# A change to a kernel

A Trainium2 kernel in raw Bass. Each change is traced through the code before it is run; then its result is given, and at the end why.

## The inputs

From the reference program:

~~~python
kernel_name = 'mk_seq_postln_d1_jaxref_r8_1ed4a5'
~~~

The reference program's inputs, by name, type and shape:

~~~text
L0_attn_u: float32 [32, 256, 128]
L0_attn_a_params: float32 [64]
L0_attn_B_w: float32 [128, 128]
L0_attn_C_w: float32 [128, 128]
L0_attn_D: float32 [128]
L0_ffn_router_w: float32 [128, 8]
L0_ffn_router_b: float32 [8]
L0_ffn_sw1: float32 [128, 256]
L0_ffn_sb1: float32 [256]
L0_ffn_sw2: float32 [256, 128]
L0_ffn_sb2: float32 [128]
L0_ffn_rw1: float32 [8, 128, 256]
L0_ffn_rb1: float32 [8, 256]
L0_ffn_rw2: float32 [8, 256, 128]
L0_ffn_rb2: float32 [8, 128]
~~~

## The kernel

This version passes the check below. Parts that the changes do not touch are left out, as marked.

~~~python
from contextlib import ExitStack
from itertools import islice
import numpy as np
import concourse.bass as bass
from concourse import mybir
F32 = mybir.dt.float32
F32R = mybir.dt.float32r
BF16 = mybir.dt.bfloat16
I32 = mybir.dt.int32
U32 = mybir.dt.uint32
ALU = mybir.AluOpType
ACT = mybir.ActivationFunctionType
AX = mybir.AxisListType.X
P = 128
SEQ = 256
NSEQ = 32
GT = 512
NG = NSEQ * SEQ // GT
TPG = GT // P
SPG = GT // SEQ
E = 8
EBITS = 3
K = 2
BLK = 256
NBLK = NG * GT * K // BLK + E
CAP = NG * GT + BLK
NULLS = NBLK - NG * GT * K // BLK
ROW = P + 2
NU = NG * GT // BLK
DEPTH = 4
UNITS_BETWEEN = 4
EARLY = NU // 2
HB = 2
HID = HB * P
B2 = 2 * HID + HB * P
B1 = B2 + P
WROW = B1 + HB
PT = 2 * TPG
QG = 4
QT = QG * TPG
SMALL, BIG = 8, 6 + E + 1
W_DONE = 4
TAB = 10 + 8 * 5
ROUTE_HALF = 9
MOMENTS, RSQRT, ROUTE, SLOT = 3, 11, 15, 2
EPS = 1e-5
PEEL = 8
LAST = 14
def shape_constants():
    n = np.arange(P)
    p = np.arange(P)
    k = np.where(p <= 64, p, p - 64)
    im = p > 64
    edge = (p == 0) | (p == 64)
    ang = 2 * np.pi * np.outer(n, k) / P
    cos, sin = np.cos(ang), np.sin(ang)
    sin[:, edge] = 0
    to_basis = np.where(im, -sin, cos)
    to_turned = np.where(im, -cos, -sin)
    to_turned[:, edge] = 0
    m = np.where(edge, 1.0, 2.0)
    from_basis = np.where(im, -sin, cos) * m / P
    from_turned = np.where(im, -cos, -sin) * m / P
    from_turned[:, edge] = 0
    omega = np.zeros((P, P))
    omega[:63] = -2 * np.sin(2 * np.pi * np.outer(np.arange(1, 64), k) / P)
    omega[:, edge] = 0
    key = np.tile(E - np.arange(E), (P, 1))
    row01 = np.zeros((P, 2))
    row01[0, 0] = row01[1, 1] = 1
    before = np.triu(np.ones((P, P)), 1)
    start = np.tile(np.arange(E) * CAP, (P, 1))
    blocks = np.tile(np.arange(NBLK), (P, 1))
    meta = np.zeros((P, NG * TPG, K, 2))
    meta[..., 1] = ((np.arange(NG * TPG)[None, :] * P + n[:, None]) * K)[..., None] + np.arange(K)
    parts = {"to_basis": to_basis, "to_turned": to_turned, "from_basis": from_basis, "from_turned": from_turned,
             "ident": np.eye(P), "omega": omega, "before": before, "key": key, "row01": row01, "start": start,
             "blocks": blocks, "meta": meta.reshape(P, -1)}
    where, at = {}, 0
    for name, part in parts.items():
        where[name] = (at, at + part.shape[1])
        at += part.shape[1]
    consts = np.concatenate(list(parts.values()), axis=1).astype(np.float32)
    pads = np.zeros(((E + NULLS) * BLK, ROW), np.float32)
    pads[:, P + 1] = NG * GT * K + np.arange(len(pads))
    return consts, pads, where
def build(nc, consts, pads, u, a_params, B_w, C_w, D, router_w, router_b, sw1, sb1, sw2, sb2, rw1, rb1, rw2, rb2, out):
    where = shape_constants()[2]
    NCONST = where["meta"][0]
    x_d = u.rearrange("b s d -> (b s) d").rearrange("(g t p) d -> g p t d", p=P, t=TPG)
    out_d = out.rearrange("b s d -> (b s) d").rearrange("(g t p) d -> g p t d", p=P, t=TPG)
    xs_d = nc.dram_tensor("slot_rows", (E * CAP + NULLS * BLK + 1, ROW), F32).ap()
    ys_d = nc.dram_tensor("results", (NG * GT * K + (E + NULLS) * BLK, P), F32).ap()
    y_d = ys_d[0:NG * GT * K, :].rearrange("(g t p k) d -> g p t (k d)", p=P, t=TPG, k=K)
    with ExitStack() as ctx:
        def sb(name, shape, dt=F32):
            return ctx.enter_context(nc.sbuf_tensor(name, shape, dt))
        def sem(name):
            return ctx.enter_context(nc.semaphore(name))
        def sems(name, n=2):
            return [sem(f"{name}{i}") for i in range(n)]
        bank = [ctx.enter_context(nc.psum_tensor(f"bank{i}", [P, 512], F32)) for i in range(8)]
        ps_xT, ps_b1, ps_b2, ps_x1T, ps_lg, ps_rank = bank[0], bank[1], bank[2], bank[3], bank[4], bank[7]
        ps_r = [bank[5], bank[6]]
        ps_t, ps_h, ps_y, ps_sh, ps_sy = bank[0:2], bank[2:4], (bank[4], bank[7]), bank[6], bank[5]
        cst = sb("cst", [P, NCONST])
        def const(name):
            return cst[:, where[name][0]:where[name][1]]
        ident = const("ident")
        row0, row1 = const("row01")[:, 0:1], const("row01")[:, 1:2]
        bw = sb("bw", [P, P])
        cw = sb("cw", [P, P])
        cwT = sb("cwT", [P, P])
        apar = sb("apar", [64, 1])
        dcol = sb("dcol", [P, 1])
        rw = sb("rw", [P, E])
        rw_hi = sb("rw_hi", [P, E], F32R)
        rw_lo = sb("rw_lo", [P, E], F32R)
        rbias = sb("rbias", [P, E])
# ... lines 120 to 127 left out
        tmpT = sb("tmpT", [P, 2, SEQ // 2])
        before = sb("before", [P, P], BF16)
        allones = sb("allones", [P, P], BF16)
        wall = sb("wall", [P, E + 1, WROW])
        wshared = sb("wshared", [P, WROW], F32R)
        xg = [sb(f"xg{i}", [P, TPG, P]) for i in range(2)]
# ... lines 134 to 176 left out
        wb = [sb(f"wb{i}", [P, WROW], F32R)[:, :] for i in range(DEPTH)]
        xt_hi = [xr_hi[i][:, 0:BLK] for i in range(2)]
        xt_lo = [xr_lo[i][:, 0:BLK] for i in range(2)]
        hid = [hh[i][:, 0, :].rearrange("p (b n) -> p b n", b=HB) for i in range(2)]
# ... lines 181 to 183 left out
        wrow = pay[0][:, :, :, :].rearrange("p t k c -> p (t k c)")[:, 0:NBLK * 4].rearrange("p (n j c) -> p n j c", j=2, c=2)
        yb = [(x1_hi, x1_lo)[g // (NG // 2)][:, bass.ts(g % (NG // 2), TPG * K * P)].bitcast(F32)
              .rearrange("p (t k d) -> p t k d", k=K, d=P) for g in range(NG)]
        total = [X1[:, g * TPG:(g + 1) * TPG, :] for g in range(NG)]
        st2 = [cosT[:, i * QT * 6:(i + 1) * QT * 6].rearrange("p (t c) -> p t c", c=6) for i in range(2)]
        mt2 = sinT[:, 0:3 * QT].rearrange("p (c t) -> p c t", c=3)
        rsq2 = sinT[:, 3 * QT:6 * QT].rearrange("p (c t) -> p c t", c=3)
        mean2, veps2 = sinT[:, 6 * QT:7 * QT], sinT[:, 7 * QT:8 * QT]
        rstd2 = [sb(f"rstd2_{i}", [P, QT]) for i in range(2)]
        nbias2 = [sb(f"nbias2_{i}", [P, QT]) for i in range(2)]
        small_in, w_in, null_in = sem("small_in"), sem("w_in"), sem("null_in")
        x_in, x1_kept, hi_kept, lo_kept = sems("x_in"), sems("x1_kept"), sems("hi_kept"), sems("lo_kept")
        scattered = sems("scattered")
        set_pe, set_act, set_dve, w_parts, tab = (
            sem(n) for n in ("set_pe", "set_act", "set_dve", "w_parts", "tab"))
        xT_ps, uT_sb, b_ps, z_sb, run_sb, rot_sb, r_ps = (
            sem(n) for n in ("xT_ps", "uT_sb", "b_ps", "z_sb", "run_sb", "rot_sb", "r_ps"))
        stats, moment, rsqrt, rstd_sb, x1_sb, x1T_ps, hi_sb, lo_sb = (
            sem(n) for n in ("stats", "moment", "rsqrt", "rstd_sb", "x1_sb", "x1T_ps", "hi_sb", "lo_sb"))
        lg_ps, lg_sb, lmax, lgs_sb, ex_sb, route, rank_ps, rank_sb, slot_step, slot_sb, pay_sb = (
            sem(n) for n in ("lg_ps", "lg_sb", "lmax", "lgs_sb", "ex_sb", "route", "rank_ps", "rank_sb",
                             "slot_step", "slot_sb", "pay_sb"))
        table, pads_in, shared_in = sem("table"), sem("pads_in"), sem("shared_in")
        xs_in, wb_in = sems("xs_in", DEPTH), sems("wb_in", DEPTH)
        xsT_ps, xt_hi_sb, xt_lo_sb, h_ps, h_sb, y_ps, y_sb, wrow_sb = (
            sem(n) for n in ("xsT_ps", "xt_hi_sb", "xt_lo_sb", "h_ps", "h_sb", "y_ps", "y_sb", "wrow_sb"))
        y_out = sems("y_out", DEPTH)
        yb_sb, sh_ps, sh_sb, sy_ps, xb_sb, sum_sb = (sem(n) for n in ("yb_sb", "sh_ps", "sh_sb", "sy_ps", "xb_sb", "sum_sb"))
        yb_in = sems("yb_in", NG)
        ysum_sb, total_sb, stats2, moment2, rsqrt2, norm2, out_sb, out_done = (
            sem(n) for n in ("ysum_sb", "total_sb", "stats2", "moment2", "rsqrt2", "norm2", "out_sb", "out_done"))
        keep_go, fetch_go, scatter_go, put_go = (sem(n) for n in ("keep_go", "fetch_go", "scatter_go", "put_go"))
        block = ctx.enter_context(nc.Block())
        def pipeline(eng, step, end=NG + 6):
            for i in range(-1, PEEL):
                step(i, i % 2)
            with eng.Fori(PEEL, LAST - 1, 2) as i:
                step(i, 0)
                step(i + 1, 1)
            for i in range(LAST, end):
                step(i, i % 2)
        def is_first(g, n=1):
            return isinstance(g, int) and g < n
        def group(i, lag):
            g = i - lag
            return g if not isinstance(g, int) or 0 <= g < NG else None
        def reused(eng, s, g, depth, each=1):
            if not is_first(g, depth):
                eng.wait_ge(s, (g - (depth - 1)) * each)
        def slot_count(g, v, depth=2):
            return (g - v) * (16 // depth) + 16
        def free_slot(eng, s, g, v, each=1, depth=2):
            if not is_first(g, depth):
                eng.wait_ge(s, slot_count(g - depth, v, depth) * each)
        def tile(a, n):
            return a[:, bass.ds(n, 1), :].rearrange("p o d -> p (o d)")
        def w1_part(w, low, b):
            return w[:, low * HID + b * P:low * HID + (b + 1) * P]
        def w2_block(w, b):
            return w[:, 2 * HID + b * P:2 * HID + (b + 1) * P].bitcast(F32)
        def bias2(w):
            return w[:, B2:B2 + P].bitcast(F32).unsqueeze(1).to_broadcast([P, BLK // P, P])
        def bias1(w, b):
            return w[:, B1 + b:B1 + b + 1].bitcast(F32)
        def blocks(eng, step):
            for n in range(DEPTH):
                step(n, n, EARLY)
            with eng.Fori(1, NU - EARLY) as k:
                for q in range(DEPTH):
                    step(k * DEPTH + q, q, k + EARLY)
            for n in range(DEPTH * (NU - EARLY), NBLK):
                step(n, n % DEPTH, None)
        def block_word(eng, n):
            return eng.value_load(btab[0:1, bass.ds(n, 1)], min_val=0, max_val=((E * CAP + (NULLS - 1) * BLK) << EBITS) + E - 1)
        def fetch_rows(eng, word, n, q):
            reused(eng, xsT_ps, n, DEPTH)
            reused(eng, wrow_sb, n, DEPTH)
            eng.sem_inc(fetch_go, 1)
            eng.dma_start(xs[q], xs_d[bass.ds(word >> EBITS, BLK), :].rearrange("(j p) c -> p j c", p=P)).then_inc(xs_in[q], 16)
        def early_units(eng, unit, first, last):
            with eng.Fori(first, last - 1, 2) as s:
                unit(s, 0)
                unit(s + 1, 1)
        @block.sync
        def _(sp):
# ... lines 269 to 276 left out
            for g in range(2):
                sp.dma_start(xg[g][:, :, :], x_d[g]).then_inc(x_in[g], 16)
            big = [(wall[:, 0:E, HID:2 * HID], rw1.rearrange("e d h -> d e h")), (wall[:, E, HID:2 * HID], sw1),
                   (b1r[0:E * HB, :], rb1.rearrange("e (b h) -> (e b) h", b=HB)),
                   (b1r[E * HB:, :], sb1.rearrange("(b h) -> b h", b=HB)),
                   (wall[:, 0:E, B2:B2 + P], rb2.partition_broadcast(P)), (wall[:, E, B2:B2 + P], sb2.partition_broadcast(P))]
            for e in range(E + 1):
                src = sw2 if e == E else rw2[e]
# ... lines 285 to 287 left out
            for dst, src in big:
                sp.dma_start(dst, src).then_inc(w_in, 16)
            sp.dma_start(xs_d[E * CAP:E * CAP + NULLS * BLK, :], pads[E * BLK:, :]).then_inc(null_in, 16)
            def step(i, v):
                g = group(i, -2)
                if g is not None and not is_first(g, 2):
                    sp.wait_ge(xT_ps, g - 1)
                    sp.dma_start(xg[v][:, :, :], x_d[bass.ds(g, 1)].rearrange("o p t d -> (o p) t d")).then_inc(x_in[v], 16)
                g = group(i, 2)
                if g is not None:
                    sp.wait_ge(x1_sb, g + 1)
                    if isinstance(g, int) and g == PEEL - 3:
                        sp.wait_ge(set_pe, 4)
                    sp.dma_start(X1[:, bass.ds(g * TPG, TPG), :], x1b[v][:, :, :]).then_inc(x1_kept[v], 16)
                g = group(i, 3)
                if g is not None:
                    w = 1 - v
                    sp.wait_ge(hi_sb, g + 1)
                    sp.dma_start(x1_hi[:, bass.ds(g * GT, GT)].bitcast(F32), xr_hi[w][:, :].bitcast(F32)).then_inc(hi_kept[w], 16)
                    sp.wait_ge(lo_sb, g + 1)
                    sp.sem_inc(keep_go, 1)
                    sp.dma_start(x1_lo[:, bass.ds(g * GT, GT)].bitcast(F32), xr_lo[w][:, :].bitcast(F32)).then_inc(lo_kept[w], 16)
            pipeline(sp, step)
            sp.wait_ge(w_parts, W_DONE)
            sp.dma_start(wshared[:, :].bitcast(F32), wall[:, E, :]).then_inc(shared_in, 16)
            sp.wait_ge(table, 1)
            for e in range(E):
                at = sp.value_load(pad_at[0:1, e:e + 1], min_val=e * CAP, max_val=(e + 1) * CAP - BLK)
                sp.dma_start(xs_d[bass.ds(at, BLK), :], pads[e * BLK:(e + 1) * BLK, :]).then_inc(pads_in, 16)
            for v in range(2):
                sp.wait_ge(scattered[v], TPG * K * NG * 8)
            sp.wait_ge(pads_in, E * 16)
            sp.wait_ge(null_in, 16)
            sp.wait_ge(table, 2)
            def fetch(n, q, s):
                word = block_word(sp, n)
                if q % 2 == 0 or is_first(n, DEPTH):
                    fetch_rows(sp, word, n, q)
                reused(sp, yb_sb, n, DEPTH)
                sp.sem_inc(fetch_go, 1)
                sp.dma_start(wb[q].bitcast(F32), wall[:, bass.ds(word & (E - 1), 1), :].rearrange("p o c -> p (o c)")).then_inc(wb_in[q], 16)
            blocks(sp, fetch)
            for q in range(DEPTH):
                sp.wait_ge(y_out[q], 2 * NBLK * 16 // DEPTH)
            for g in range(NG):
                sp.dma_start(yb[g].rearrange("p t k d -> p t (k d)"), y_d[g]).then_inc(yb_in[g], 16)
            for g in range(NG):
                sp.wait_ge(out_sb, g + 1)
                sp.dma_start(out_d[g], total[g]).then_inc(out_done, 16)
            sp.wait_ge(out_done, NG * 16)
        @block.tensor
        def _(pe):
            mm = pe.matmul
            pe.wait_ge(small_in, SMALL * 16)
            mm(ps_b1[:, 0:1], const("omega")[0:63, :], apar[0:63, :], start=True, stop=True).then_inc(set_pe, 1)
            mm(ps_b2[:, 0:P], bw[:, :], const("to_basis"), start=True, stop=True)
            mm(ps_b2[:, P:2 * P], bw[:, :], const("to_turned"), start=True, stop=True)
            pe.transpose(ps_b2[:, 2 * P:3 * P], cw[:, :], ident).then_inc(set_pe, 1)
            pe.wait_ge(set_act, 1)
            mm(ps_x1T[:, 0:P], const("from_basis"), cwT[:, :], start=True, stop=True)
            mm(ps_x1T[:, P:2 * P], const("from_turned"), cwT[:, :], start=True, stop=True).then_inc(set_pe, 1)
            pe.wait_ge(w_in, BIG * 16)
            pe.transpose(ps_lg[:, 0:(E + 1) * HB], b1r[:, :], ident[0:(E + 1) * HB, 0:(E + 1) * HB]).then_inc(set_pe, 1)
            def step(i, v):
                w = 1 - v
                g = group(i, 0)
                if g is not None:
                    pe.wait_ge(uT_sb, g + 1)
                    if is_first(g):
                        pe.wait_ge(set_act, 2)
                        pe.wait_ge(tab, 2)
                    reused(pe, z_sb, g, 1)
                    mm(ps_b1[:, :], g1T[:, :], uT[v][:, :], start=True, stop=True)
                    mm(ps_b2[:, :], g2T[:, :], uT[v][:, :], start=True, stop=True).then_inc(b_ps, 1)
# ... lines 362 to 407 left out
                if g is not None:
# ... lines 409 to 413 left out
                    for t in range(TPG):
                        last = pe.transpose(ps_x1T[:, t * P:(t + 1) * P], x1b[v][:, t, :], ident)
                    last.then_inc(x1T_ps, 1)
            pipeline(pe, step)
# ... lines 418 to 422 left out
            pe.wait_ge(shared_in, 16)
            def split3(o, w, b, xh, xl):
                mm(o, w1_part(w, 0, b), xh, start=True, stop=False)
                mm(o, w1_part(w, 1, b), xh, start=False, stop=False)
                return mm(o, w1_part(w, 0, b), xl, start=False, stop=True)
            def second(ps, h, w):
                for j in range(BLK // P):
                    o = ps[:, j * P:(j + 1) * P]
                    for b in range(HB):
                        last = mm(o, h[:, b, j * P:(j + 1) * P], w2_block(w, b), start=b == 0, stop=b == HB - 1)
                return last
            def turn(n, q):
                pe.wait_ge(xs_in[q], slot_count(n, q, DEPTH))
                reused(pe, xt_hi_sb, n, 2)
                reused(pe, xt_lo_sb, n, 2)
                for j in range(2):
                    last = pe.transpose(ps_t[q % 2][:, j * P:(j + 1) * P], xs[q][:, j, 0:P], ident)
                last.then_inc(xsT_ps, 1)
            def first_layer(n, q):
                v = q % 2
                pe.wait_ge(wb_in[q], slot_count(n, q, DEPTH))
                pe.wait_ge(xt_hi_sb, n + 1)
                pe.wait_ge(xt_lo_sb, n + 1)
                reused(pe, h_sb, n, 2)
                for b in range(HB):
                    last = split3(ps_h[v][:, b * BLK:(b + 1) * BLK], wb[q], b, xt_hi[v], xt_lo[v])
                last.then_inc(h_ps, 1)
            def second_layer(n, q):
                pe.wait_ge(h_sb, n + 1)
                reused(pe, y_sb, n, 2)
                second(ps_y[q % 2], hid[q % 2], wb[q]).then_inc(y_ps, 1)
            def shared_first(s):
                reused(pe, sh_sb, s, 1)
                c = bass.ds(s * BLK, BLK)
                for b in range(HB):
                    last = split3(ps_sh[:, b * BLK:(b + 1) * BLK], wshared[:, :], b, x1_hi[:, c], x1_lo[:, c])
                last.then_inc(sh_ps, 1)
            def shared_second(s, v=0):
                pe.wait_ge(sh_sb, s + 1)
                reused(pe, sum_sb, s, 1)
                second(ps_sy, hid_s[v], wshared[:, :]).then_inc(sy_ps, 1)
            def early(s, v):
                shared_first(s)
                shared_second(s - 1, 1 - v)
            def step(n, q, s):
                if not isinstance(n, int) or n + 1 < NBLK:
                    turn(n + 1, (q + 1) % DEPTH)
                first_layer(n, q)
                if not is_first(n):
                    second_layer(n - 1, (q - 1) % DEPTH)
                if s is not None and q == 0:
                    shared_first(s)
                if s is not None and q == 2:
                    shared_second(s)
            shared_first(0)
            shared_first(1)
            shared_second(0)
            early_units(pe, early, 2, EARLY)
            shared_second(EARLY - 1, 1)
            pe.wait_ge(lg_sb, NG)
            pe.wait_ge(rank_sb, NG)
            turn(0, 0)
            blocks(pe, step)
            second_layer(NBLK - 1, (NBLK - 1) % DEPTH)
        @block.gpsimd
        def _(pool):
            pool.wait_ge(small_in, SMALL * 16)
            pool.tensor_copy(rw_hi[:, :], rw[:, :]).then_inc(w_parts, 1)
            pool.wait_ge(w_parts, 1)
            pool.tensor_tensor(rw_lo[:, :], rw[:, :], rw_hi[:, :].bitcast(F32), ALU.subtract).then_inc(w_parts, 1)
            pool.wait_ge(w_in, BIG * 16)
            pool.tensor_copy(wall[:, :, 0:HID].bitcast(F32R), wall[:, :, HID:2 * HID]).then_inc(w_parts, 1)
            pool.wait_ge(w_parts, 3)
            lo = wall[:, :, HID:2 * HID]
            pool.tensor_tensor(lo.bitcast(F32R), lo, wall[:, :, 0:HID], ALU.subtract).then_inc(w_parts, 1)
            def scatter(g, v):
                pool.wait_ge(pay_sb, g + 1)
                pool.sem_inc(scatter_go, 1)
                for t in range(TPG):
                    for k in range(K):
                        pool.indirect_dma_start(xs_d, bass.IndirectOffsetOnAxis(ap=sidx[v][:, t, k:k + 1], axis=0),
                                                pay[v][:, t, k, :], None).then_inc(scattered[v], 16)
            with pool.Fori(0, NG - 1, 2) as g:
                scatter(g, 0)
                scatter(g + 1, 1)
            def put(n, q):
                pool.wait_ge(y_sb, n + 1)
                pool.sem_inc(put_go, 1)
                for j in range(2):
                    pool.indirect_dma_start(ys_d, bass.IndirectOffsetOnAxis(ap=yidx[q][:, j:j + 1], axis=0),
                                            yo[q][:, j, :], None).then_inc(y_out[q], 16)
            with pool.Fori(0, NBLK // DEPTH) as k:
                for q in range(DEPTH):
                    put(k * DEPTH + q, q)
            pool.wait_ge(sum_sb, NU)
            for g in range(NG):
                pool.wait_ge(yb_in[g], 16)
                pool.tensor_tensor(total[g], total[g], yb[g][:, :, 0, :], ALU.add).then_inc(ysum_sb, 1)
        @block.scalar
        def _(act):
            act.wait_ge(set_pe, 2)
            act.copy(cwT[:, :], ps_b2[:, 2 * P:3 * P]).then_inc(set_act, 1)
            act.copy(g1T[:, :], ps_b2[:, 0:P])
            act.copy(g2T[:, :], ps_b2[:, P:2 * P]).then_inc(set_act, 1)
            act.wait_ge(set_pe, 3)
            act.copy(m1T[:, :], ps_x1T[:, 0:P])
            act.copy(m2T[:, :], ps_x1T[:, P:2 * P]).then_inc(set_act, 1)
            act.wait_ge(set_pe, 4)
            act.copy(wall[:, :, B1:B1 + HB], ps_lg[:, 0:(E + 1) * HB].rearrange("p (e b) -> p e b", b=HB)).then_inc(set_act, 1)
            def step(i, v):
                w = 1 - v
                g = group(i, -1)
                if g is not None:
                    act.wait_ge(xT_ps, g + 1)
                    reused(act, r_ps, g, 2)
                    act.copy(uT[w][:, :], ps_xT[:, :]).then_inc(uT_sb, 1)
                g = group(i, 2)
                if g is not None:
                    act.wait_ge(x1T_ps, g + 1)
                    reused(act, lg_ps, g, 2)
                    free_slot(act, hi_kept[v], g, v)
                    act.copy(xr_hi[v][:, :], ps_x1T[:, :]).then_inc(hi_sb, 1)
                g = group(i, 6)
                if g is not None:
                    act.wait_ge(slot_sb, g + (2 - v))
                    act.wait_ge(x1_kept[v], slot_count(g, v))
                    free_slot(act, scattered[v], g, v, TPG * K)
                    c = bass.ds(g * TPG, TPG)
                    act.copy(pay[v][:, :, :, 0:P], X1[:, c, :].unsqueeze(2).to_broadcast([P, TPG, K, P]))
                    act.copy(pay[v][:, :, :, P:ROW], meta[:, c, :, :])
                    act.copy(sidx[v][:, :, :], slots[:, c, :]).then_inc(pay_sb, 1)
                g = group(i, 4) if v == 0 else None
                if g is not None:
                    act.wait_ge(lgs_sb, g + 2)
                    if not is_first(g, 2):
                        act.wait_ge(route, g * ROUTE)
                    act.activation(ex[:, :, :], lgs[:, :, :], ACT.Exp).then_inc(ex_sb, 2)
                g = group(i, 1)
                if g is not None:
                    act.wait_ge(rstd_sb, g + 1)
                    reused(act, x1T_ps, g, 2)
                    free_slot(act, x1_kept[w], g, w)
                    for t in range(TPG):
                        last = act.activation(x1b[w][:, t, :], ps_r[w][:, t * P:(t + 1) * P], ACT.Identity,
                                              bias=nbias[w][:, t:t + 1], scale=rstd[w][:, t:t + 1])
                    last.then_inc(x1_sb, 1)
            def shared_hidden(s, v=0):
                act.wait_ge(sh_ps, s + 1)
                reused(act, sy_ps, s, 2)
                for b in range(HB):
                    last = act.activation(hid_s[v][:, b, :], ps_sh[:, b * BLK:(b + 1) * BLK], ACT.Gelu, bias=bias1(wshared[:, :], b))
                last.then_inc(sh_sb, 1)
            pipeline(act, step, NG + 4)
# ... lines 576 to 578 left out
                    shared_hidden(s, s % 2)
                step(i, i % 2)
            early_units(act, shared_hidden, 2 * UNITS_BETWEEN, EARLY)
            act.wait_ge(lg_ps, NG)
            for v in range(2):
                act.wait_ge(hi_kept[v], NG * 8)
            def step(n, q, s):
                if not isinstance(n, int) or n + 1 < NBLK:
                    high(n + 1, (q + 1) % 2)
                hidden(n, q)
                ahead = n + DEPTH - 1
                if q % 2 == 0 and not is_first(ahead, DEPTH) and not (isinstance(ahead, int) and ahead >= NBLK):
                    fetch_rows(act, block_word(act, ahead), ahead, (q - 1) % DEPTH)
                if s is not None and q == 0:
                    act.wait_ge(sy_ps, s)
                    shared_hidden(s)
            def high(n, v):
                act.wait_ge(xsT_ps, n + 1)
                reused(act, h_ps, n, 2)
                act.copy(xt_hi[v], ps_t[v][:, 0:BLK]).then_inc(xt_hi_sb, 1)
            def hidden(n, q):
                v = q % 2
                act.wait_ge(h_ps, n + 1)
                reused(act, y_ps, n, 2)
                for b in range(HB):
                    last = act.activation(hid[v][:, b, :], ps_h[v][:, b * BLK:(b + 1) * BLK], ACT.Gelu, bias=bias1(wb[q], b))
                last.then_inc(h_sb, 1)
            high(0, 0)
            blocks(act, step)
            for g in range(NG):
                act.wait_ge(norm2, g // QG + 1)
                for t in range(TPG):
                    c = slice(g % QG * TPG + t, g % QG * TPG + t + 1)
                    x, v = total[g][:, t, :], g // QG % 2
                    last = act.activation(x, x, ACT.Identity, bias=nbias2[v][:, c], scale=rstd2[v][:, c])
                last.then_inc(out_sb, 1)
        @block.vector
        def _(dve):
            T = dve.tensor_tensor
            def linker(s, inc=1):
                n = [0]
                def link(base, ins):
                    n[0] += inc
                    ins.then_inc(s, inc)
                    dve.wait_ge(s, base + n[0])
                return link, n
            link, links = linker(tab)
            dve.wait_ge(small_in, SMALL * 16)
            link(0, dve.tensor_scalar(lam[:, 7:8], dcol[:, :], 1.0, None, ALU.add))
            dve.tensor_scalar(skip[:, :], ident, lam[:, 7:8], None, ALU.mult)
            dve.tensor_copy(before[:, :], const("before"))
            dve.memset(allones[:, :], 1.0)
            dve.memset(chosen[:, PT, :], 0.0)
            dve.tensor_copy(carry[:, :], const("start")).then_inc(set_dve, 1)
            dve.wait_ge(set_pe, 1)
            link(0, dve.tensor_copy(lam[:, 2:3], ps_b1[:, 0:1]))
            link(0, T(lam[:, 3:4], lam[:, 2:3], lam[:, 2:3], ALU.mult))
            link(0, dve.tensor_scalar(lam[:, 4:5], lam[:, 3:4], 1.0, None, ALU.add))
            link(0, dve.reciprocal(lam[:, 5:6], lam[:, 4:5]))
            link(0, dve.tensor_scalar(lam[:, 6:7], lam[:, 3:4], -1.0, 1.0, ALU.mult, ALU.add))
# ... lines 639 to 662 left out
            def seqs(a):
                return a.rearrange("p (s t) -> p s t", s=SPG)
            def linked(s, inc=1):
                n = [0]
                def link(base, ins):
                    n[0] += inc
                    ins.then_inc(s, inc)
                    yield
                    dve.wait_ge(s, base + n[0])
                return link, n
            def in_turns(*chains):
                chains = list(chains)
                while chains:
                    for c in list(chains):
                        if next(c, chains) is chains:
                            chains.remove(c)
# ... lines 679 to 723 left out
            def low_parts(g, v):
                dve.wait_ge(x1T_ps, g + 1)
                dve.wait_ge(hi_sb, g + 1)
                reused(dve, lg_ps, g, 2)
                free_slot(dve, lo_kept[v], g, v)
                T(xr_lo[v][:, :], ps_x1T[:, :], xr_hi[v][:, :].bitcast(F32), ALU.subtract).then_inc(lo_sb, 1)
                yield
            def norm(g, w):
                dve.wait_ge(r_ps, g + 1)
                for t in range(TPG):
                    last = dve.bn_stats(st[:, t, :], ps_r[w][:, t * P:(t + 1) * P])
                last.then_inc(stats, 1)
                yield
                dve.wait_ge(stats, g + 1)
                yield from moments(moment, g, st, mt, mean, veps)
                reused(dve, x1_sb, g, 2)
                yield from reciprocal_root(rsqrt, g, veps[:, :], rsq, rstd[w][:, :])
                dve.scalar_tensor_tensor(out=nbias[w][:, :], in0=mean[:, :], scalar=-1.0, in1=rstd[w][:, :],
                                         op0=ALU.mult, op1=ALU.mult).then_inc(rstd_sb, 1)
            def routed(g):
                dve.wait_ge(lg_ps, g + 2)
                T(lg[:, :, :], ps_lg[:, 0:PT * E].rearrange("p (t e) -> p t e", e=E),
                  rbias[:, :].unsqueeze(1).to_broadcast(per_e), ALU.add).then_inc(lg_sb, 2)
                yield
                dve.wait_ge(lg_sb, g + 2)
# ... lines 749 to 757 left out
                def over_e(a):
                    return a.unsqueeze(2).to_broadcast(per_e)
# ... lines 760 to 763 left out
                def largest(p, top, best, mask):
                    yield from link(base, dve.reduce_max(top, p, AX))
                    yield from link(base, T(eq[:, 0, :, :], p, over_e(top), ALU.is_equal))
                    yield from link(base, T(eq[:, 1, :, :], eq[:, 0, :, :], keys, ALU.mult))
                    yield from link(base, dve.reduce_max(best, eq[:, 1, :, :], AX))
                    yield from link(base, T(mask, eq[:, 1, :, :], over_e(best), ALU.is_equal))
# ... lines 770 to 778 left out
            def slotted(g):
                dve.wait_ge(rank_ps, g + 2)
                link, n = linked(slot_step, 2)
                base = g * SLOT
                ps = ps_rank[:, 0:(PT + 1) * E].rearrange("p (t e) -> p t e", e=E)
                yield from link(base, T(rank[:, :, :], ps[:, 0:PT, :], carry[:, :].unsqueeze(1).to_broadcast(per_e), ALU.add))
                T(carry[:, :], ps[:, PT, :], carry[:, :], ALU.add).then_inc(rank_sb, 2)
                yield from link(base, T(hrank[:, :, :, :], hot[:, :, :, :], rank[:, :, :].unsqueeze(1).to_broadcast([P, K, PT, E]),
                                        ALU.mult))
                assert n[0] == 2 * SLOT
                dve.reduce_sum(slots[:, bass.ds(g * TPG, PT), :].rearrange("p t k -> p k t"), hrank[:, :, :, :], AX).then_inc(slot_sb, 2)
                yield
            def state(i, v):
                if group(i, 0) is not None:
                    yield from turned(group(i, 0), v)
                if group(i, 2) is not None:
                    yield from low_parts(group(i, 2), v)
            pair = [iter(())]
            def router(i, v):
                if v == 0 and group(i, 6) is not None:
                    yield from slotted(group(i, 6))
                if v == 0:
                    pair[0] = iter(()) if group(i, 4) is None else routed(group(i, 4))
                yield from islice(pair[0], ROUTE_HALF) if v == 0 else pair[0]
            def step(i, v):
                chains = [state(i, v)]
                if group(i, 1) is not None:
                    chains.append(norm(group(i, 1), 1 - v))
                chains.append(router(i, v))
                in_turns(*chains)
# ... lines 809 to 812 left out
            dve.wait_ge(rank_sb, NG)
            dve.tensor_copy(pad_at[:, :], carry[0:1, :]).then_inc(table, 1)
            link(base, T(cnt, carry[0:1, :], const("start")[0:1, :], ALU.subtract))
            link(base, dve.tensor_scalar(bti[:, :], cnt, float(BLK - 1), None, ALU.add))
# ... lines 817 to 830 left out
            dve.scalar_tensor_tensor(out=btab[:, :], in0=bsum[:, 1, :], scalar=float(1 << EBITS), in1=bsum[:, 0, :],
                                     op0=ALU.mult, op1=ALU.add).then_inc(table, 1)
            dve.wait_ge(shared_in, 16)
            for v in range(2):
# ... lines 835 to 837 left out
            dve.wait_ge(xT_ps, NG)
            dve.wait_ge(pay_sb, EARLY * BLK // GT)
            def step(n, q, s):
                if not isinstance(n, int) or n + 1 < NBLK:
                    low(n + 1, (q + 1) % DEPTH)
                if not is_first(n):
                    weigh(n - 1, (q - 1) % DEPTH)
                if s is not None and q == 3:
                    add_shared(s)
            def add_shared(s):
                x = X1[:, bass.ds(s * (BLK // P), BLK // P), :]
                T(x, x, bias2(wshared[:, :]), ALU.add).then_inc(xb_sb, 1)
                dve.wait_ge(xb_sb, s + 1)
                dve.wait_ge(sy_ps, s + 1)
                T(x, ps_sy[:, 0:BLK].rearrange("p (j d) -> p j d", d=P), x, ALU.add).then_inc(sum_sb, 1)
            def block_rows(n):
                return wrow[:, bass.ds(n, 1), :, :].rearrange("p o j c -> p (o j) c")
            def low(n, q):
                v = q % 2
                dve.wait_ge(xt_hi_sb, n + 1)
                reused(dve, h_ps, n, 2)
                T(xt_lo[v], ps_t[v][:, 0:BLK], xt_hi[v].bitcast(F32), ALU.subtract).then_inc(xt_lo_sb, 1)
                dve.wait_ge(xs_in[q], slot_count(n, q, DEPTH))
                dve.tensor_copy(block_rows(n), xs[q][:, :, P:ROW]).then_inc(wrow_sb, 1)
            def weigh(n, q):
                dve.wait_ge(wrow_sb, n + 1)
                free_slot(dve, y_out[q], n, q, 2, DEPTH)
                dve.tensor_copy(yidx[q][:, :], block_rows(n)[:, :, 1])
                dve.wait_ge(y_ps, n + 1)
                T(yo[q], ps_y[q % 2][:, 0:BLK].rearrange("p (j d) -> p j d", d=P), bias2(wb[q]), ALU.add).then_inc(yb_sb, 1)
                dve.wait_ge(yb_sb, n + 1)
                T(yo[q], yo[q], block_rows(n)[:, :, 0:1].to_broadcast([P, 2, P]), ALU.mult).then_inc(y_sb, 1)
            with dve.Fori(0, EARLY) as s:
                add_shared(s)
            dve.wait_ge(pay_sb, NG)
            low(0, 0)
            blocks(dve, step)
            weigh(NBLK - 1, (NBLK - 1) % DEPTH)
            dve.wait_ge(sum_sb, NU)
            def sums(q):
                for r in range(QG):
                    g = q * QG + r
                    dve.wait_ge(ysum_sb, g + 1)
                    T(total[g], total[g], yb[g][:, :, 1, :], ALU.add).then_inc(total_sb, 1)
                    yield
                    dve.wait_ge(total_sb, g + 1)
                    for t in range(TPG):
                        ins = dve.bn_stats(st2[q % 2][:, r * TPG + t, :], total[g][:, t, :])
                        if r == QG - 1 and t == TPG - 1:
                            ins.then_inc(stats2, 1)
                        yield
            def norm_sums(q):
                v = q % 2
                dve.wait_ge(stats2, q + 1)
                yield from moments(moment2, q, st2[v], mt2, mean2, veps2)
                reused(dve, out_sb, q, 2, QG)
                yield from reciprocal_root(rsqrt2, q, veps2[:, :], rsq2, rstd2[v][:, :])
                dve.scalar_tensor_tensor(out=nbias2[v][:, :], in0=mean2[:, :], scalar=-1.0, in1=rstd2[v][:, :],
                                         op0=ALU.mult, op1=ALU.mult).then_inc(norm2, 1)
            in_turns(sums(0))
            for q in range(1, NG // QG):
                in_turns(norm_sums(q - 1), sums(q))
            in_turns(norm_sums(NG // QG - 1))
_INS = ['L0_attn_u', 'L0_attn_a_params', 'L0_attn_B_w', 'L0_attn_C_w', 'L0_attn_D', 'L0_ffn_router_w', 'L0_ffn_router_b',
        'L0_ffn_sw1', 'L0_ffn_sb1', 'L0_ffn_sw2', 'L0_ffn_sb2', 'L0_ffn_rw1', 'L0_ffn_rb1', 'L0_ffn_rw2', 'L0_ffn_rb2']
_OUTS = [((NSEQ, SEQ, P), 'float32')]
def kernel(**inputs):
    import numpy as _np
    import concourse.bacc as _bacc
    from concourse import mybir as _mybir
    from concourse.bass_utils import run_bass_kernel_spmd as _run
    nc = _bacc.Bacc("TRN2", target_bir_lowering=False, num_devices=1)
    arrays, args = {}, []
    consts, pads, _ = shape_constants()
    for name, a in [("consts", consts), ("pads", pads)] + [(n, inputs[n]) for n in _INS]:
        a = _np.ascontiguousarray(a)
        arrays[f"in_{name}_dram"] = a
        args.append(nc.dram_tensor(f"in_{name}_dram", a.shape, _mybir.dt.from_np(a.dtype), kind="ExternalInput").ap())
    for i, (shape, dtype) in enumerate(_OUTS):
        dt = _mybir.dt.from_np(_np.dtype(dtype))
        args.append(nc.dram_tensor(f"out_{i}_dram", shape, dt, kind="ExternalOutput").ap())
    build(nc, *args)
    r = _run(nc, [arrays], core_ids=[0])
    got = tuple(r.results[0][f"out_{i}_dram"] for i in range(len(_OUTS)))
    return got[0]
~~~

## The check

Each version is built for the chip and then run in the instruction-level simulator with its race detector on. The run must end, and the outputs must be finite and agree with the reference within bounds. A version can fail by a data race, a semaphore race, a deadlock, NaN or inf, wrong values, a read of memory that it has not written, or a refusal by the build. The simulator fills memory that was never written with NaN and refuses most reads of bytes that still belong to an earlier tile.

## Change 1, to the kernel above

~~~diff
--- before.py
+++ after.py
@@ -38,6 +38,10 @@
 PT = 2 * TPG
 QG = 4
 QT = QG * TPG
+NORM_TURNS = 1
+POOL_SUMS = range(QG - 1, NG, QG)
+POOL_NORMS = range(NG - QG - 2, NG - QG)
+DVE_NORMS = range(NG - QG + 1, NG - 1)
 SMALL, BIG = 8, 6 + E + 1
 W_DONE = 4
 TAB = 10 + 8 * 5
@@ -66,15 +70,13 @@
     omega[:63] = -2 * np.sin(2 * np.pi * np.outer(np.arange(1, 64), k) / P)
     omega[:, edge] = 0
     key = np.tile(E - np.arange(E), (P, 1))
-    row01 = np.zeros((P, 2))
-    row01[0, 0] = row01[1, 1] = 1
     before = np.triu(np.ones((P, P)), 1)
     start = np.tile(np.arange(E) * CAP, (P, 1))
     blocks = np.tile(np.arange(NBLK), (P, 1))
     meta = np.zeros((P, NG * TPG, K, 2))
     meta[..., 1] = ((np.arange(NG * TPG)[None, :] * P + n[:, None]) * K)[..., None] + np.arange(K)
     parts = {"to_basis": to_basis, "to_turned": to_turned, "from_basis": from_basis, "from_turned": from_turned,
-             "ident": np.eye(P), "omega": omega, "before": before, "key": key, "row01": row01, "start": start,
+             "ident": np.eye(P), "omega": omega, "before": before, "key": key, "start": start,
              "blocks": blocks, "meta": meta.reshape(P, -1)}
     where, at = {}, 0
     for name, part in parts.items():
@@ -107,7 +109,6 @@
         def const(name):
             return cst[:, where[name][0]:where[name][1]]
         ident = const("ident")
-        row0, row1 = const("row01")[:, 0:1], const("row01")[:, 1:2]
         bw = sb("bw", [P, P])
         cw = sb("cw", [P, P])
         cwT = sb("cwT", [P, P])
@@ -210,8 +211,8 @@
         y_out = sems("y_out", DEPTH)
         yb_sb, sh_ps, sh_sb, sy_ps, xb_sb, sum_sb = (sem(n) for n in ("yb_sb", "sh_ps", "sh_sb", "sy_ps", "xb_sb", "sum_sb"))
         yb_in = sems("yb_in", NG)
-        ysum_sb, total_sb, stats2, moment2, rsqrt2, norm2, out_sb, out_done = (
-            sem(n) for n in ("ysum_sb", "total_sb", "stats2", "moment2", "rsqrt2", "norm2", "out_sb", "out_done"))
+        ysum_sb, total_sb, stats2, moment2, rsqrt2, norm2, out_sb, out_done, out_pool, out_dve, pool_total = (
+            sem(n) for n in ("ysum_sb", "total_sb", "stats2", "moment2", "rsqrt2", "norm2", "out_sb", "out_done", "out_pool", "out_dve", "pool_total"))
         keep_go, fetch_go, scatter_go, put_go = (sem(n) for n in ("keep_go", "fetch_go", "scatter_go", "put_go"))
         block = ctx.enter_context(nc.Block())
         def pipeline(eng, step, end=NG + 6):
@@ -253,6 +254,12 @@
                     step(k * DEPTH + q, q, k + EARLY)
             for n in range(DEPTH * (NU - EARLY), NBLK):
                 step(n, n % DEPTH, None)
+        def normalise(eng, g):
+            v = g // QG % 2
+            for t in range(TPG):
+                x, c = total[g][:, t, :], slice(g % QG * TPG + t, g % QG * TPG + t + 1)
+                last = eng.tensor_scalar(x, x, rstd2[v][:, c], nbias2[v][:, c], ALU.mult, ALU.add)
+            return last
         def block_word(eng, n):
             return eng.value_load(btab[0:1, bass.ds(n, 1)], min_val=0, max_val=((E * CAP + (NULLS - 1) * BLK) << EBITS) + E - 1)
         def fetch_rows(eng, word, n, q):
@@ -314,25 +321,42 @@
             for e in range(E):
                 at = sp.value_load(pad_at[0:1, e:e + 1], min_val=e * CAP, max_val=(e + 1) * CAP - BLK)
                 sp.dma_start(xs_d[bass.ds(at, BLK), :], pads[e * BLK:(e + 1) * BLK, :]).then_inc(pads_in, 16)
+            sp.wait_ge(table, 2)
+            def fetch_weights(word, n, q):
+                reused(sp, yb_sb, n, DEPTH)
+                sp.sem_inc(fetch_go, 1)
+                sp.dma_start(wb[q][:, 0:2 * HID].bitcast(F32), wall[:, bass.ds(word & (E - 1), 1), 0:2 * HID].rearrange("p o c -> p (o c)")).then_inc(wb_in[q], 16)
+            for n in range(DEPTH):
+                fetch_weights(block_word(sp, n), n, n)
             for v in range(2):
                 sp.wait_ge(scattered[v], TPG * K * NG * 8)
             sp.wait_ge(pads_in, E * 16)
             sp.wait_ge(null_in, 16)
-            sp.wait_ge(table, 2)
-            def fetch(n, q, s):
+            for n in range(DEPTH):
+                fetch_rows(sp, block_word(sp, n), n, n)
+            def fetch(n, q):
                 word = block_word(sp, n)
-                if q % 2 == 0 or is_first(n, DEPTH):
-                    fetch_rows(sp, word, n, q)
-                reused(sp, yb_sb, n, DEPTH)
-                sp.sem_inc(fetch_go, 1)
-                sp.dma_start(wb[q].bitcast(F32), wall[:, bass.ds(word & (E - 1), 1), :].rearrange("p o c -> p (o c)")).then_inc(wb_in[q], 16)
-            blocks(sp, fetch)
+                fetch_rows(sp, word, n, q)
+                if not is_first(n - 1, DEPTH):
+                    fetch_weights(block_word(sp, n - 1), n - 1, (q - 1) % DEPTH)
+                fetch_weights(word, n, q)
+            fetch(DEPTH, 0)
+            with sp.Fori(1, (NBLK - 2) // DEPTH) as k:
+                fetch(k * DEPTH + 2, 2)
+                fetch(k * DEPTH + 4, 0)
+            fetch(NBLK - 2, 2)
+            fetch_weights(block_word(sp, NBLK - 1), NBLK - 1, DEPTH - 1)
             for q in range(DEPTH):
                 sp.wait_ge(y_out[q], 2 * NBLK * 16 // DEPTH)
             for g in range(NG):
                 sp.dma_start(yb[g].rearrange("p t k d -> p t (k d)"), y_d[g]).then_inc(yb_in[g], 16)
             for g in range(NG):
-                sp.wait_ge(out_sb, g + 1)
+                if g in POOL_NORMS:
+                    sp.wait_ge(out_pool, g - POOL_NORMS[0] + 1)
+                elif g in DVE_NORMS:
+                    sp.wait_ge(out_dve, g - DVE_NORMS[0] + 1)
+                else:
+                    sp.wait_ge(out_sb, sum(k not in POOL_NORMS and k not in DVE_NORMS for k in range(g + 1)))
                 sp.dma_start(out_d[g], total[g]).then_inc(out_done, 16)
             sp.wait_ge(out_done, NG * 16)
         @block.tensor
@@ -438,19 +462,23 @@
                 for j in range(2):
                     last = pe.transpose(ps_t[q % 2][:, j * P:(j + 1) * P], xs[q][:, j, 0:P], ident)
                 last.then_inc(xsT_ps, 1)
+            def expert_of(n):
+                word = block_word(pe, n)
+                return wall[:, bass.ds(word & (E - 1), 1), :].rearrange("p o c -> p (o c)").bitcast(F32R)
             def first_layer(n, q):
                 v = q % 2
                 pe.wait_ge(wb_in[q], slot_count(n, q, DEPTH))
                 pe.wait_ge(xt_hi_sb, n + 1)
                 pe.wait_ge(xt_lo_sb, n + 1)
                 reused(pe, h_sb, n, 2)
+                w = wb[q]
                 for b in range(HB):
-                    last = split3(ps_h[v][:, b * BLK:(b + 1) * BLK], wb[q], b, xt_hi[v], xt_lo[v])
+                    last = split3(ps_h[v][:, b * BLK:(b + 1) * BLK], w, b, xt_hi[v], xt_lo[v])
                 last.then_inc(h_ps, 1)
             def second_layer(n, q):
                 pe.wait_ge(h_sb, n + 1)
                 reused(pe, y_sb, n, 2)
-                second(ps_y[q % 2], hid[q % 2], wb[q]).then_inc(y_ps, 1)
+                second(ps_y[q % 2], hid[q % 2], expert_of(n)).then_inc(y_ps, 1)
             def shared_first(s):
                 reused(pe, sh_sb, s, 1)
                 c = bass.ds(s * BLK, BLK)
@@ -518,6 +546,12 @@
             for g in range(NG):
                 pool.wait_ge(yb_in[g], 16)
                 pool.tensor_tensor(total[g], total[g], yb[g][:, :, 0, :], ALU.add).then_inc(ysum_sb, 1)
+                if g in POOL_SUMS:
+                    pool.wait_ge(ysum_sb, g + 1)
+                    pool.tensor_tensor(total[g], total[g], yb[g][:, :, 1, :], ALU.add).then_inc(pool_total, 1)
+            pool.wait_ge(norm2, POOL_NORMS[0] // QG + 1)
+            for g in POOL_NORMS:
+                normalise(pool, g).then_inc(out_pool, 1)
         @block.scalar
         def _(act):
             act.wait_ge(set_pe, 2)
@@ -585,10 +619,10 @@
             def step(n, q, s):
                 if not isinstance(n, int) or n + 1 < NBLK:
                     high(n + 1, (q + 1) % 2)
-                hidden(n, q)
                 ahead = n + DEPTH - 1
                 if q % 2 == 0 and not is_first(ahead, DEPTH) and not (isinstance(ahead, int) and ahead >= NBLK):
                     fetch_rows(act, block_word(act, ahead), ahead, (q - 1) % DEPTH)
+                hidden(n, q)
                 if s is not None and q == 0:
                     act.wait_ge(sy_ps, s)
                     shared_hidden(s)
@@ -606,6 +640,8 @@
             high(0, 0)
             blocks(act, step)
             for g in range(NG):
+                if g in POOL_NORMS or g in DVE_NORMS:
+                    continue
                 act.wait_ge(norm2, g // QG + 1)
                 for t in range(TPG):
                     c = slice(g % QG * TPG + t, g % QG * TPG + t + 1)
@@ -877,10 +913,13 @@
             def sums(q):
                 for r in range(QG):
                     g = q * QG + r
-                    dve.wait_ge(ysum_sb, g + 1)
-                    T(total[g], total[g], yb[g][:, :, 1, :], ALU.add).then_inc(total_sb, 1)
-                    yield
-                    dve.wait_ge(total_sb, g + 1)
+                    if g in POOL_SUMS:
+                        dve.wait_ge(pool_total, POOL_SUMS.index(g) + 1)
+                    else:
+                        dve.wait_ge(ysum_sb, g + 1)
+                        T(total[g], total[g], yb[g][:, :, 1, :], ALU.add).then_inc(total_sb, 1)
+                        yield
+                        dve.wait_ge(total_sb, sum(k not in POOL_SUMS for k in range(g + 1)))
                     for t in range(TPG):
                         ins = dve.bn_stats(st2[q % 2][:, r * TPG + t, :], total[g][:, t, :])
                         if r == QG - 1 and t == TPG - 1:
@@ -896,8 +935,12 @@
                                          op0=ALU.mult, op1=ALU.mult).then_inc(norm2, 1)
             in_turns(sums(0))
             for q in range(1, NG // QG):
-                in_turns(norm_sums(q - 1), sums(q))
+                norms = norm_sums(q - 1)
+                in_turns(norms, sums(q), *[norms] * (NORM_TURNS - 1))
             in_turns(norm_sums(NG // QG - 1))
+            dve.wait_ge(norm2, NG // QG)
+            for g in DVE_NORMS:
+                normalise(dve, g).then_inc(out_dve, 1)
 _INS = ['L0_attn_u', 'L0_attn_a_params', 'L0_attn_B_w', 'L0_attn_C_w', 'L0_attn_D', 'L0_ffn_router_w', 'L0_ffn_router_b',
         'L0_ffn_sw1', 'L0_ffn_sb1', 'L0_ffn_sw2', 'L0_ffn_sb2', 'L0_ffn_rw1', 'L0_ffn_rb1', 'L0_ffn_rw2', 'L0_ffn_rb2']
 _OUTS = [((NSEQ, SEQ, P), 'float32')]
~~~

### Trace

1. The diff, hunk by hunk.
- Constants: `NORM_TURNS`, `POOL_SUMS` = 3,7,11,15, `POOL_NORMS` = 10,11, `DVE_NORMS` = 13,14 (NG = 16, QG = 4).
- `row01`, `row0`, `row1` removed from the constant table.
- Semaphores `out_pool`, `out_dve`, `pool_total` added.
- `normalise` added: in-place `tensor_scalar` on `total[g]`.
- Sync: waits reordered. `fetch_weights` copies `wb[q][:, 0:2 * HID]` instead of the whole row. The block loop is rewritten and the output waits split by engine.
- Tensor: `expert_of`; the second layer reads its weights from `wall`.
- Pool: second sums for `POOL_SUMS`, two normalisations.
- Scalar: `fetch_rows` moves before `hidden`; final loop skips four groups.
- Vector: `sums` waits on `pool_total` for pool groups; `in_turns` call reshaped; two normalisations at the end.

2. Constant table. `where` is built from `parts`, so `NCONST` and all later offsets shrink by 2 consistently, and `meta` still ends the row. No printed line uses `row0` or `row1` any more. Lines that are left out might, and that cannot be judged here.

3. The fetch loop trips. NBLK = 16·512·2/256 + 8 = 72. Prologue: weights 0..3, then rows 0..3. `fetch(4, 0)`: rows 4; `is_first(3, 4)` holds, so only weights 4. The Fori runs k = 1..16: k=1 gives rows 6, weights 5, 6, then rows 8, weights 7, 8; k=16 gives rows 66, weights 65, 66, then rows 68, weights 67, 68. Then `fetch(70, 2)` gives rows 70, weights 69, 70, and finally weights 71. Every block gets weights once, in slot n mod 4. Odd rows come from Scalar: `ahead = n + 3` for even n, first n = 2 giving 5, last n = 68 giving 71. Each slot of `xs_in` and `wb_in` gets 18 increments of 16, which matches `slot_count`.

4. Could the loop deadlock, rows now preceding older weights? Rows 8 wait `xsT_ps >= 5` and `wrow_sb >= 5`. `low(4)` needs `h_ps >= 3`, which is first layers 0..2, whose weights are already issued. Weights 7 wait `yb_sb >= 4`, block 3, also already supplied. On Scalar, `fetch_rows` for n = 2 waits `xsT_ps >= 2` and `wrow_sb >= 2`, both served by turns and `low` of blocks 0 and 1, neither of which needs `hidden(2)`. No cycle appears.

5. Is `wb` safe to fill before the scatters end? `fetch_weights` reads `btab` after `sp.wait_ge(table, 2)` and `wall` after `sp.wait_ge(w_parts, W_DONE)`. `wb0`..`wb3` are allocated under their own names. Reuse waits `yb_sb`, which Vector raises after `y_ps`, so reads of the slot by the first layer, Gelu and bias addition precede the overwrite.

6. What does each reader of `wb[q]` take? HID = 256, so `2 * HID` = 512; B2 = 768, B1 = 896, WROW = 898. Before the change the DMA wrote all 898 columns; after it, columns 0..511.
- `first_layer` uses `w1_part`: columns 0..511. Covered.
- `second_layer` now takes columns 512..767 from `wall` through `expert_of`. Covered.
- Scalar `hidden` keeps `bias=bias1(wb[q], b)`: columns 896 and 897. That line is not in the diff.
- Vector `weigh` keeps `bias2(wb[q])`: columns 768..895. That line is not in the diff either.
The last two regions have no writer left.

7. Does another line write those columns? The only printed write to `wb` is the DMA in `fetch_weights`. `wb` is built by `sb(f"wb{i}", [P, WROW], F32R)`, and no printed view carves it out under another name. `wshared` does get a full row from `wall[:, E, :]`, but that is a different buffer. The left-out lines are unchanged, and the old full-row DMA would have overwritten the first contents of every slot, so a fill there would have had no use. The columns hold the simulator's NaN fill.

8. Following it: block 0, `hidden(0, 0)`. `h_ps` reaches 1, Scalar computes Gelu(ps_h + bias) with bias from `wb0[:, 896]`, which is NaN; the Trainium skill gives ACTIVATE as func(scale·in + bias), so every element of `hid[0]` becomes NaN. The second layer spreads it to `ps_y`, `weigh` adds a further NaN from columns 768..895, and `put` writes it to `ys_d`. The final sums read those rows into `total[g]` and then the output. This needs no particular schedule.

9. Is PE's `value_load` of `btab` in `expert_of` ordered? `second_layer(0)` runs after `first_layer(0)` waited `wb_in[0]`, whose DMA was issued after `table` reached 2. The same chain orders `wall` after `w_parts` 4. Rows 768..897 of `wall` also exist, but nobody copies them to `wb`.

10. The tail. Pool sum g=3: `pool.wait_ge(ysum_sb, 4)` sits between its two additions, so the eight cores are ordered. Vector waits `pool_total` 1 for g=3, 4 for g=15. `total_sb` targets count non-pool groups: g=4 waits 4, g=14 waits 12; agreed.
`POOL_NORMS` wait `norm2 >= 3`, the third batch, using `rstd2[0]`. Batch 3 writes `rstd2[1]` after `out_sb >= 8`, and groups 0..7 are all Scalar's, so that count still means what it did. Sync's waits on `out_sb` for 8, 9, 12, 15 are 9, 10, 11, 12; Scalar emits exactly 12. `out_pool` and `out_dve` targets are 1 and 2. Vector waits `norm2 >= 4` before reading `nbias2`. Scalar and Vector touch different groups.

11. Operand legality of `normalise`: two `[P, 1]` scalars, both F32 in SBUF, `total[g]` in SBUF; Pool touches no PSUM.

12. Weighing. Ordering, trips and counts hold in the printed lines. The fault is certain on every schedule: bias columns 768..897 of `wb` lose their writer while `bias1(wb[q], b)` and `bias2(wb[q])` still read them. It is at root an unwritten read, but since such memory holds NaN, it should show first as NaN out of the Gelu of block 0; a report as an unwritten read is the alternative. The forecast is a NaN failure.

Verdict before the run: it produces NaN or inf (chance of passing: 4 in 100).

### Result

The version read memory that it had not written, or went out of bounds.

~~~text
RuntimeError: Attempt to read data for sbuf tensor wb0 (id: 77) accessed memory that's uninitialized
~~~

## Trying a fix

Steps 6 and 7 found this: the uninitialized sbuf tensor `wb0` in the message is slot 0, whose columns 768 to 897 lost their writer. A repair must supply both biases; fetching `B2:WROW` separately keeps columns 512 to 767 out of the copy.

~~~diff
--- before.py
+++ after.py
@@ -326,5 +326,6 @@
                 reused(sp, yb_sb, n, DEPTH)
                 sp.sem_inc(fetch_go, 1)
-                sp.dma_start(wb[q][:, 0:2 * HID].bitcast(F32), wall[:, bass.ds(word & (E - 1), 1), 0:2 * HID].rearrange("p o c -> p (o c)")).then_inc(wb_in[q], 16)
+                for lo, hi in ((0, 2 * HID), (B2, WROW)):
+                    sp.dma_start(wb[q][:, lo:hi].bitcast(F32), wall[:, bass.ds(word & (E - 1), 1), lo:hi].rearrange("p o c -> p (o c)")).then_inc(wb_in[q], 16)
             for n in range(DEPTH):
                 fetch_weights(block_word(sp, n), n, n)
@@ -468,5 +469,5 @@
             def first_layer(n, q):
                 v = q % 2
-                pe.wait_ge(wb_in[q], slot_count(n, q, DEPTH))
+                pe.wait_ge(wb_in[q], slot_count(n, q, DEPTH) * 2)
                 pe.wait_ge(xt_hi_sb, n + 1)
                 pe.wait_ge(xt_lo_sb, n + 1)
~~~

Each slot now receives columns 0 to 511 and 768 to 897, and `first_layer` waits for 32 per fetch, so Gelu and `weigh` follow both copies through `h_ps` and `y_ps`. Refills still wait for `yb_sb`. The new risks are a left-out wait on `wb_in` that counts 16 and the extra dynamic DMA in the loop. Faults in the reordered fetches or the tail, hidden so far, could also surface; the printed counts favour a pass. Chance of passing: 80 in 100.

The patched version passed the check.

The run confirms that fetching columns 0 to 511 and 768 to 897, with the doubled wait in `first_layer`, passes; the patched version was not run on a chip. The patch cures the fault and keeps `expert_of` and the narrower copy, but gives up the single DMA per fetch. Another place to mend is the two bias readers, which could take their columns from `wall`. Neither hunk was tested alone.

## Why change 1 failed

The deciding rule is the message's own: most reads of SBUF bytes that nothing has written stop the run, these bias reads among them. Before the change the same bias readers were safe because the DMA filled all `WROW` = 898 columns of `wb[q]`.

The message names no instruction. `weigh(0)` must wait for `y_ps`, which follows `h_sb`, so the read in Scalar's `hidden(0, 0)` comes first and is likely the one. A chip would be harmed: it would add whatever those bytes hold as biases.

The trace in hindsight. The cause was right, but the forecast kind of failure was not: the run stopped as an uninitialised read, not as NaN. Step 6 decided it by listing the readers of `wb[q]` against columns 0..511; step 7 found no other printed writer, and for the left-out lines rests on its argument about the old full-row DMA.

Step 12 is false in "it should show first as NaN out of the Gelu of block 0": the read of `wb0` is refused before that Gelu has a result, so step 8's spread of NaN was not reached. Step 9 is wrong to say "Rows 768..897 of `wall`": they are columns. The counts recompute: 18 fills per slot, `out_sb` 12, `total_sb` 12 for group 14.

The failing run did not reach the end of the orderings in steps 4, 9 and 10. The patched version ran through them and passed, with two weight DMAs per fetch instead of one.

To carry over. When a change narrows a copy into a buffer, list every reader of that buffer on every engine, bias operands included, and check that each column read still has a writer. In this checker most unwritten SBUF reads, bias operands included, are refused at the read, before their NaN can spread.
